# A change to a kernel

A Trainium2 kernel in Tile for eight cores. Each change is traced through the code before it is run; then its result is given, and at the end why.

## The inputs

From the reference program:

~~~python
kernel_name = 'mk_adj_ffn_d1_adj_r2_f8a32e'
_drawn_inputs = setup_float32
def setup_float32(seed: int=0):
    np.random.seed(seed)
    _w = jnp.asarray
    def _rec_inputs():
        import jax
        import jax.numpy as jnp
        _gk = jax.random.key(0)
        x = -0.0005207 + 1.001 * jax.random.normal(jax.random.fold_in(_gk, 1), (2048, 128), jnp.float32)
        _a = jax.random.bernoulli(jax.random.fold_in(_gk, 2), 0.00390625, (2048, 2048))
        _a = jnp.logical_or(_a, jnp.swapaxes(_a, -1, -2))
        _a = jnp.logical_or(_a, jnp.eye(2048, dtype=bool))
        _af = _a.astype(jnp.float32)
        _af = _af * jax.random.uniform(jax.random.fold_in(_gk, 3), (2048, 2048), jnp.float32, 0.05, 1)
        adj = _af
        return (x, adj)
    x, adj = _rec_inputs()
    def _L0_gnn_setup():
        import jax, jax.numpy as jnp
        import numpy as np
        key = jax.random.key(0)
        k1, k2, k3, k4 = jax.random.split(key, 4)
        N, F_in, F_out = (4096, 128, 128)
        x = jax.random.normal(k1, (N, F_in), dtype=jnp.float32)
        adj = jax.random.uniform(k2, (N, N), dtype=jnp.float32)
        lim = 1.0 / np.sqrt(F_in)
        W = jax.random.uniform(k3, (F_out, F_in), dtype=jnp.float32, minval=-lim, maxval=lim)
        b = jax.random.uniform(k4, (F_out,), dtype=jnp.float32, minval=-lim, maxval=lim)
        return {'x': x, 'adj': adj, 'W': W, 'b': b}
    _L0_gnn_all = _L0_gnn_setup()
    _L0_gnn_in = {k: v for k, v in _L0_gnn_all.items() if k in ('W', 'b')}
    del _L0_gnn_all
    def _L0_ffn_setup():
        import jax, jax.numpy as jnp
        import numpy as np
        D_MODEL = 128
        N_EXPERTS = 16
        HIDDEN = 256
        SCALE = 0.02
        key = jax.random.key(0)
        ks = jax.random.split(key, 5)
        x = jax.random.normal(ks[0], (4, 4096, D_MODEL), dtype=jnp.float32)
        gate_w = jax.random.normal(ks[1], (D_MODEL, N_EXPERTS), dtype=jnp.float32) * SCALE
        gate_b = jnp.zeros((N_EXPERTS,), dtype=jnp.float32)
        w1 = jax.random.normal(ks[2], (N_EXPERTS, D_MODEL, HIDDEN), dtype=jnp.float32) * SCALE
        w2 = jax.random.normal(ks[3], (N_EXPERTS, D_MODEL, HIDDEN), dtype=jnp.float32) * SCALE
        w3 = jax.random.normal(ks[4], (N_EXPERTS, HIDDEN, D_MODEL), dtype=jnp.float32) * SCALE
        return {'x': x, 'gate_w': gate_w, 'gate_b': gate_b, 'w1': w1, 'w2': w2, 'w3': w3}
    _L0_ffn_all = _L0_ffn_setup()
    _L0_ffn_in = {k: v for k, v in _L0_ffn_all.items() if k in ('gate_w', 'gate_b', 'w1', 'w2', 'w3')}
    del _L0_ffn_all
    return {'x': x, 'adj': adj, 'L0_gnn_W': _L0_gnn_in['W'], 'L0_gnn_b': _L0_gnn_in['b'], 'L0_ffn_gate_w': _L0_ffn_in['gate_w'], 'L0_ffn_gate_b': _L0_ffn_in['gate_b'], 'L0_ffn_w1': _L0_ffn_in['w1'], 'L0_ffn_w2': _L0_ffn_in['w2'], 'L0_ffn_w3': _L0_ffn_in['w3']}
def setup_float32(seed=0):
    import zlib
    import numpy as np
    out = dict(_drawn_inputs(seed))
    spreads = {'L0_ffn_gate_b': (0.0, 0.8)}
    factors = {'L0_ffn_gate_w': 8.0, 'L0_ffn_w1': 8.0, 'L0_ffn_w2': 8.0, 'L0_ffn_w3': 8.0}
    for name, (base, spread) in spreads.items():
        noise = np.random.default_rng([zlib.crc32(name.encode()), seed]).standard_normal(out[name].shape)
        drawn = base * np.exp(spread * noise) if base else spread * noise
        out[name] = jnp.asarray(drawn.astype(out[name].dtype))
    for name, factor in factors.items():
        out[name] = (out[name] * factor).astype(out[name].dtype)
    return out
def setup_inputs():
    return {k: jnp.asarray(v).astype(jnp.bfloat16) for k, v in setup_float32(0).items()}
~~~

## The kernel

This version passes the check below. Lines that stand in the diff are not repeated here, as marked.

~~~python
import concourse.bass as bass
import concourse.tile as tile
from concourse import mybir
F32 = mybir.dt.float32
BF16 = mybir.dt.bfloat16
F16 = mybir.dt.float16
# ... lines 7 to 14 stand in the diff
    W, b = ins["L0_gnn_W"], ins["L0_gnn_b"]
    gw, gb = ins["L0_ffn_gate_w"], ins["L0_ffn_gate_b"]
# ... lines 17 to 269 stand in the diff
            (recv,) = cc.sems
            inc = cc.remote_dma_broadcast_einops(og[:], obf, remote_sem=recv, repeat="R p f -> S p R f")
            cc.wait_inc(recv, inc, acquire=[og[:]])
        nc.sync.dma_start(out=out.rearrange("(r p t) d -> p r (t d)", r=8, t=2), in_=og[:])
~~~

## The check

Each version is built for the chip and then run in the instruction-level simulator with its race detector on. The run must end, and the outputs must be finite and agree with the reference within bounds. A version can fail by a data race, a semaphore race, a deadlock, NaN or inf, wrong values, a read of memory that it has not written, or a refusal by the build. The simulator fills memory that was never written with NaN and refuses most reads of bytes that still belong to an earlier tile. Tile gives a tile its slot at its first write; tiles of one tag take their slots in the order in which the code first writes them, while other ready work may be reordered; a deadlock over slots is found when the kernel is built. The race detector takes semaphore waits and drains, with what follows from them, as order. Queue order serves between TensorE's matmuls and transposes, except in the row-tile case below; on another engine it does not order a compute instruction's write after an earlier compute instruction's read, whatever the distance. It also counts as data races, when nothing orders them, two engines on one PSUM bank and 32-partition quadrant, reads included; two matmuls from different row tiles of one tiling mode into one bank and quadrant; and two Pool instructions in which different Q7 cores both read or both write the same 16 partitions, the cores being counted from each operand's start partition. A wait on an engine's compute instruction covers its earlier compute instructions. Most reads of SBUF or PSUM bytes last written under another tensor's name are refused, padding included.

## Change 1, to the kernel above

~~~diff
--- before.py
+++ after.py
@@ -7,8 +7,10 @@
 ALU = mybir.AluOpType
 ACT = mybir.ActivationFunctionType
 AX = mybir.AxisListType
+ET = mybir.EngineType
 def input_shard_spec():
-    return {"adj": (("core_a", "core_b", "hbm"), None)}
+    own = ("core_a", "core_b", "hbm")
+    return {"adj": (own, None), "x": (own, None)}
 def kernel(tc, ins, outs):
     nc = tc.nc
     x, adj = ins["x"], ins["adj"]
@@ -17,253 +19,276 @@
     w1, w2, w3 = ins["L0_ffn_w1"], ins["L0_ffn_w2"], ins["L0_ffn_w3"]
     out = outs[0]
     E = 16
+    WA, WB, WC, WD, WE, WF = 0, 0, 0, 0, 0, 0
     from contextlib import ExitStack
     ctx = ExitStack()
     with ctx:
         cp = ctx.enter_context(tc.sbuf_pool(name="cp", bufs=1))
         wk = ctx.enter_context(tc.sbuf_pool(name="wk", bufs=4))
-        pid = nc.scalar.partition_id()
+        pp = ctx.enter_context(tc.psum_pool(name="pp", bufs=1))
+        ctx.enter_context(tc.manual_schedule(engines={ET.PE, ET.Activation, ET.DVE, ET.Pool, ET.SP}))
         x_own = cp.tile([128, 2, 128], BF16, name="x_own")
-        nc.scalar.dma_start(out=x_own[:], in_=x[bass.ds(pid * 256, 256), :].rearrange("(p t) d -> p t d", t=2))
+        nc.sync.dma_start(out=x_own[:], in_=x.rearrange("(p t) d -> p t d", t=2))
         adjv = adj.rearrange("(p t) j -> p t j", t=2)
+        chunks = [(0, 0, 1024), (0, 1024, 1024), (1, 0, 1024), (1, 1024, 512), (1, 1536, 512)]
         adj_sb = []
-        for h in range(2):
-            for t in range(2):
-                a = cp.tile([128, 1024], BF16, name=f"adj{h}{t}")
-                nc.sync.dma_start(out=a[:], in_=adjv[:, t, h * 1024:(h + 1) * 1024])
-                adj_sb.append(a)
+        for t, o, n in chunks:
+            a = cp.tile([128, n], BF16, name=f"adj{t}{o}")
+            nc.sync.dma_start(out=a[:], in_=adjv[:, t, o:o + n])
+            adj_sb.append(a)
         W_sb = cp.tile([128, 128], BF16, name="W_sb")
-        nc.gpsimd.dma_start(out=W_sb[:], in_=W[:, :])
-        b_bc = cp.tile([128, 128], BF16, name="b_bc")
-        nc.gpsimd.dma_start(out=b_bc[:], in_=b[None, :].to_broadcast([128, 128]) if len(b.shape) == 1 else b)
+        nc.scalar.dma_start(out=W_sb[:], in_=W[:, :])
+        b_row = cp.tile([1, 128], BF16, name="b_row")
+        nc.scalar.dma_start(out=b_row[:], in_=b[None, :])
+        nc.scalar.preload_act_table(ACT.Silu)
         gw_sb = cp.tile([128, E], BF16, name="gw_sb")
-        nc.gpsimd.dma_start(out=gw_sb[:], in_=gw[:, :])
-        gb_sb = cp.tile([1, E], BF16, name="gb_sb")
-        nc.gpsimd.dma_start(out=gb_sb[:], in_=gb[None, :])
-        x_sb = cp.tile([128, 8, 2, 128], BF16, name="x_sb")
-        xv = x.rearrange("(r p t) d -> p r t d", r=8, t=2)
-        for h in range(2):
-            nc.sync.dma_start(out=x_sb[:, 4 * h:4 * h + 4], in_=xv[:, 4 * h:4 * h + 4])
+        nc.sync.dma_start(out=gw_sb[:], in_=gw[:, :])
+        gb_bc = cp.tile([128, E], BF16, name="gb_bc")
+        nc.sync.dma_start(out=gb_bc[:], in_=gb[None, :].to_broadcast([128, E]))
         w1_sb = [cp.tile([128, 4, 256], BF16, name=f"w1_{q}") for q in range(4)]
         w2_sb = [cp.tile([128, 4, 256], BF16, name=f"w2_{q}") for q in range(4)]
         w3_sb = [cp.tile([128, 4, 2, 128], BF16, name=f"w3_{q}") for q in range(4)]
         w1v = w1.rearrange("e d h -> d e h")
         w2v = w2.rearrange("e d h -> d e h")
         w3v = w3.rearrange("e (p k) o -> p e k o", k=2)
+        nc.sync.dma_start(out=w1_sb[0][:], in_=w1v[:, 0:4])
+        nc.sync.dma_start(out=w2_sb[0][:], in_=w2v[:, 0:4])
+        late = []
+        idb = cp.tile([128, 128], BF16, name="idb")
+        nc.gpsimd.memset(idb[:], 1.0)
+        nc.gpsimd.affine_select(out=idb[:], in_=idb[:], pattern=[[-1, 128]], compare_op=ALU.is_equal, fill=0.0, base=0, channel_multiplier=1)
+        id16 = cp.tile([128, 128], F16, name="id16")
+        nc.gpsimd.tensor_copy(out=id16[:], in_=idb[:])
+        neghalf = cp.tile([128, 4], F32, name="neghalf")
+        nc.gpsimd.memset(neghalf[:], -0.5)
+        idf = cp.tile([128, 128], F32, name="idf")
+        nc.gpsimd.tensor_copy(out=idf[:], in_=idb[:])
+        cen = cp.tile([128, 128], F32, name="cen")
+        nc.gpsimd.tensor_scalar(out=cen[:], in0=idf[:], scalar1=-1.0 / 128, scalar2=None, op0=ALU.add)
+        iota = cp.tile([128, E], F32, name="iota")
+        nc.gpsimd.iota(iota[:], pattern=[[1, E]], base=0, channel_multiplier=0, allow_small_or_imprecise_dtypes=True)
+        one_r = cp.tile([1, 128], BF16, name="one_r")
+        nc.gpsimd.memset(one_r[:], 1.0)
+        st = cp.tile([128, 2, 6], F32, name="st")
+        mv = cp.tile([128, 2, 2], F32, name="mv")
+        rst = cp.tile([128, 2], F32, name="rst")
+        xh = cp.tile([128, 2, 128], F16, name="xh")
+        xhT = cp.tile([128, 2, 128], F16, name="xhT")
+        WT = cp.tile([128, 128], BF16, name="WT")
+        sm = cp.tile([128, 2, 128], F32, name="sm")
+        adjT = cp.tile([128, 2, 16, 128], BF16, name="adjT")
+        degp = cp.tile([128, 5], F32, name="degp")
+        degt = cp.tile([128, 1], F32, name="degt")
+        deg = cp.tile([128, 2], F32, name="deg")
+        m0 = cp.tile([128, 2], F32, name="m0")
+        dv0 = cp.tile([128, 2], F32, name="dv0")
+        dfin = cp.tile([128, 2], F32, name="dfin")
+        zo = [cp.tile([128, 128], F16, name=f"zo{t}") for t in range(2)]
+        zg = [cp.tile([128, 8, 128], F16, name=f"zg{t}") for t in range(2)]
+        xr = cp.tile([128, 2, 128], F32, name="xr")
+        x1 = cp.tile([128, 2, 128], F32, name="x1")
+        junk2 = cp.tile([128, 1024], BF16, name="junk2")
+        junk = cp.tile([128, 1024], BF16, name="junk")
+        def rowsum(c):
+            nc.vector.tensor_scalar(out=junk[:, 0:chunks[c][2]], in0=adj_sb[c][:], scalar1=1.0, scalar2=0.0, op0=ALU.mult, op1=ALU.add, accum_out=degp[:, c:c + 1])
+        def adj_tr(c):
+            t, o, n = chunks[c]
+            ps = pp.tile([128, n // 128, 128], BF16, name="tps", tag="T", bufs=2)
+            for k in range(n // 128):
+                c0 = (k // 2) * 256 + k % 2
+                nc.tensor.transpose(ps[:, k], adj_sb[c][:, c0:c0 + 255:2], idb[:])
+            return ps, adjT[:, t, o // 128:(o + n) // 128]
+        def zprime(t):
+            nc.vector.tensor_scalar(out=m0[:, t:t + 1], in0=deg[:, t:t + 1], scalar1=0.0, scalar2=32.0, op0=ALU.not_equal, op1=ALU.mult)
+            nc.vector.tensor_scalar(out=sm[:, t], in0=so[:, t], scalar1=m0[:, t:t + 1], scalar2=None, op0=ALU.mult)
+        def zscale(t):
+            nc.vector.scalar_tensor_tensor(out=zo[t][:], in0=dv0[:, t:t + 1].to_broadcast([128, 128]), scalar=3.0e38, in1=sm[:, t], op0=ALU.min, op1=ALU.mult)
+        wz = cp.tile([128, 512], BF16, name="wz")
+        nc.vector.memset(wz[:], 0.0)
+        wps_ = pp.tile([128, 512], F32, name="warm", tag="O", bufs=1)
+        def warm(n, cols=512):
+            for _ in range(n):
+                nc.tensor.matmul(wps_[:, 0:cols], lhsT=wz[:, 0:128], rhs=wz[:, 0:cols], start=True, stop=True)
+        warm(WA)
+        wps = pp.tile([128, 128], BF16, name="wps", tag="H2", bufs=3)
+        nc.tensor.transpose(wps[:], W_sb[:], idb[:])
+        nc.scalar.copy(out=WT[:], in_=wps[:])
+        for t in range(2):
+            nc.vector.bn_stats(out=st[:, t], in_=x_own[:, t])
+        for t in range(2):
+            nc.vector.bn_aggr(out=mv[:, t], in_=st[:, t])
+        nc.vector.tensor_scalar(out=rst[:], in0=mv[:, :, 1], scalar1=1e-5, scalar2=None, op0=ALU.add)
+        nc.gpsimd.tensor_tensor(out=rst[:], in0=rst[:], in1=neghalf[:, 0:2], op=ALU.pow)
+        nc.scalar.activation(out=junk2[:], in_=adj_sb[0][:], func=ACT.Copy, accum_out=degp[:, 0:1])
+        for t in range(2):
+            nc.vector.tensor_scalar(out=xh[:, t], in0=x_own[:, t], scalar1=mv[:, t, 0:1], scalar2=rst[:, t:t + 1], op0=ALU.subtract, op1=ALU.mult)
+        ps0, dst0 = adj_tr(0)
+        xps = pp.tile([128, 2, 128], F16, name="xps", tag="H2", bufs=3)
+        for t in range(2):
+            nc.tensor.transpose(xps[:, t], xh[:, t], id16[:])
+        nc.scalar.copy(out=xhT[:], in_=xps[:])
+        nc.scalar.copy(out=dst0, in_=ps0[:])
+        rowsum(1)
+        nc.vector.scalar_tensor_tensor(out=deg[:, 0:1], in0=degp[:, 0:1], scalar=1.0, in1=degp[:, 1:2], op0=ALU.add, op1=ALU.add)
+        warm(WB)
+        ps, dst = adj_tr(1)
+        nc.scalar.copy(out=dst, in_=ps[:])
+        so = pp.tile([128, 2, 128], F32, name="so", tag="H2", bufs=3)
+        nc.tensor.matmul(so[:], lhsT=one_r[:], rhs=b_row.unsqueeze(1).to_broadcast([1, 2, 128]), start=True, stop=False)
+        for t in range(2):
+            nc.tensor.matmul(so[:, t], lhsT=xhT[:, t], rhs=WT[:], start=False, stop=t == 1)
+        gw32 = cp.tile([128, E], F32, name="gw32")
+        nc.scalar.copy(out=gw32[:], in_=gw_sb[:])
+        rowsum(2)
+        with tc.collective(replica_groups=[list(range(8))], shared_outs=[zg[0][:], zg[1][:]], sems=2) as cc:
+            s0, s1 = cc.sems
+            nc.gpsimd.tensor_tensor(out=dv0[:, 0:1], in0=deg[:, 0:1], in1=neghalf[:, 0:1], op=ALU.pow)
+            zprime(0)
+            warm(WC)
+            ps, dst = adj_tr(2)
+            nc.scalar.copy(out=dst, in_=ps[:])
+            rowsum(3)
+            nc.vector.scalar_tensor_tensor(out=degt[:], in0=degp[:, 2:3], scalar=1.0, in1=degp[:, 3:4], op0=ALU.add, op1=ALU.add)
+            rowsum(4)
+            nc.vector.tensor_tensor(out=deg[:, 1:2], in0=degt[:], in1=degp[:, 4:5], op=ALU.add)
+            nc.gpsimd.tensor_tensor(out=dv0[:, 1:2], in0=deg[:, 1:2], in1=neghalf[:, 0:1], op=ALU.pow)
+            zscale(0)
+            zprime(1)
+            zscale(1)
+            ps3, dst3 = adj_tr(3)
+            ps4, dst4 = adj_tr(4)
+            nc.vector.tensor_copy(out=dst3, in_=ps3[:])
+            nc.vector.tensor_copy(out=dst4, in_=ps4[:])
+            i0 = cc.remote_dma_broadcast_einops(zg[0][:], zo[0][:], remote_sem=s0, repeat="R p f -> S p R f")
+            i1 = cc.remote_dma_broadcast_einops(zg[1][:], zo[1][:], remote_sem=s1, repeat="R p f -> S p R f")
+            cc.wait_inc(s0, i0, acquire=[zg[0][:]])
+            cc.wait_inc(s1, i1, acquire=[zg[1][:]])
+        gps = pp.tile([128, E], F32, name="gps", tag="H2", bufs=3)
+        nc.tensor.matmul(gps[:], lhsT=cen[:], rhs=gw32[:], start=True, stop=True)
+        gwc = cp.tile([128, E], F32, name="gwc")
+        nc.scalar.copy(out=gwc[:], in_=gps[:])
+        warm(WD)
+        for t in range(2):
+            nc.vector.scalar_tensor_tensor(out=dfin[:, t:t + 1], in0=dv0[:, t:t + 1], scalar=3.0e38, in1=m0[:, t:t + 1], op0=ALU.min, op1=ALU.mult)
+            nc.vector.tensor_scalar(out=dfin[:, t:t + 1], in0=dfin[:, t:t + 1], scalar1=1.0 / 1024, scalar2=None, op0=ALU.mult)
+            nc.vector.scalar_tensor_tensor(out=xr[:, t], in0=zo[t][:], scalar=dfin[:, t:t + 1], in1=x_own[:, t], op0=ALU.mult, op1=ALU.add)
+        ag = [pp.tile([128, 128], F32, name=f"ag{t}", tag="H1", bufs=2) for t in range(2)]
+        for tj in range(2):
+            for t in range(2):
+                for r in range(8):
+                    mm = nc.tensor.matmul(ag[t][:], lhsT=adjT[:, t, 2 * r + tj], rhs=zg[tj][:, r], start=tj == 0 and r == 0, stop=tj == 1 and r == 7)
+                    if tj == 1 and t == 0 and r == 0:
+                        gate_mm = mm
         for q in range(4):
             s = slice(4 * q, 4 * q + 4)
-            nc.sync.dma_start(out=w1_sb[q][:], in_=w1v[:, s])
-            nc.sync.dma_start(out=w2_sb[q][:], in_=w2v[:, s])
-            nc.sync.dma_start(out=w3_sb[q][:], in_=w3v[:, s])
-        idf = cp.tile([128, 128], F32, name="idf")
-        nc.gpsimd.memset(idf[:], 1.0)
-        nc.gpsimd.affine_select(out=idf[:], in_=idf[:], pattern=[[-1, 128]], compare_op=ALU.is_equal, fill=0.0, base=0, channel_multiplier=1)
-        idb = cp.tile([128, 128], BF16, name="idb")
-        nc.gpsimd.tensor_copy(out=idb[:], in_=idf[:])
-        neghalf = cp.tile([128, 4], F32, name="neghalf")
-        nc.gpsimd.memset(neghalf[:], -0.5)
-        ones32 = cp.tile([1, 128], F32, name="ones32")
-        nc.gpsimd.memset(ones32[:], 1.0)
-        iota4 = cp.tile([128, 4, 32], F32, name="iota4")
-        nc.gpsimd.iota(iota4[:], pattern=[[4, 4], [1, 32]], base=0, channel_multiplier=0, allow_small_or_imprecise_dtypes=True)
-        nc.gpsimd.memset(iota4[:, :, 4:32], -1.0)
-        selv = cp.tile([128, 4, 128], BF16, name="selv")
-        nc.gpsimd.memset(selv[:], 1.0)
-        for g in range(4):
-            nc.gpsimd.affine_select(out=selv[32 * g:32 * g + 32], in_=selv[32 * g:32 * g + 32], pattern=[[-1, 4], [0, 128]], compare_op=ALU.is_equal, fill=0.0, base=0, channel_multiplier=1)
-        gw32 = cp.tile([128, E], F32, name="gw32")
-        nc.gpsimd.tensor_copy(out=gw32[:], in_=gw_sb[:])
-        gb32 = cp.tile([1, E], F32, name="gb32")
-        nc.gpsimd.tensor_copy(out=gb32[:], in_=gb_sb[:])
-        st = cp.tile([128, 2, 6], F32, name="st")
-        mv = cp.tile([128, 2, 2], F32, name="mv")
-        for t in range(2):
-            nc.vector.bn_stats(out=st[:, t], in_=x_own[:, t])
-            nc.vector.bn_aggr(out=mv[:, t], in_=st[:, t])
-        rst = cp.tile([128, 2], F32, name="rst")
-        nc.vector.tensor_scalar(out=rst[:], in0=mv[:, :, 1], scalar1=1e-5, scalar2=None, op0=ALU.add)
-        nc.gpsimd.tensor_tensor(out=rst[:], in0=rst[:], in1=neghalf[:, 0:2], op=ALU.pow)
-        wm = cp.tile([128, 1], F32, name="wm")
-        nc.vector.tensor_reduce(out=wm[:], in_=W_sb[:], axis=AX.X, op=ALU.add)
-        nc.vector.tensor_scalar(out=wm[:], in0=wm[:], scalar1=1.0 / 128, scalar2=None, op0=ALU.mult)
-        Wc32 = cp.tile([128, 128], F32, name="Wc32")
-        nc.vector.tensor_scalar(out=Wc32[:], in0=W_sb[:], scalar1=wm[:], scalar2=None, op0=ALU.subtract)
-        WT = cp.tile([128, 2, 128], BF16, name="WT")
-        adjT = cp.tile([128, 2, 16, 128], BF16, name="adjT")
-        xT = cp.tile([128, 16, 128], BF16, name="xT")
-        xTo = cp.tile([128, 2, 128], BF16, name="xTo")
-        zs = cp.tile([128, 16, 129], F16, name="zs")
-        degp = cp.tile([128, 2, 2], F32, name="degp")
-        junk = cp.tile([128, 1024], BF16, name="junk")
-        xr = cp.tile([128, 2, 128], F32, name="xr")
-        x1 = cp.tile([128, 2, 128], F32, name="x1")
-        with tc.psum_pool(name="pa", bufs=1) as pa:
-            wps = pa.tile([128, 512], F32, name="wps", tag="small")
-            nc.tensor.transpose(wps[:, 0:128], Wc32[:], idf[:])
-            nc.vector.tensor_copy(out=WT[:, 0], in_=wps[:, 0:128])
-            nc.vector.tensor_tensor(out=WT[:, 1], in0=wps[:, 0:128], in1=WT[:, 0], op=ALU.subtract)
-            for c in range(4):
-                h, t = c // 2, c % 2
-                if t == 0:
-                    nc.vector.tensor_reduce(out=degp[:, t, h:h + 1], in_=adj_sb[c][:], axis=AX.X, op=ALU.add)
-                else:
-                    nc.scalar.activation(out=junk[:], in_=adj_sb[c][:], func=ACT.Copy, accum_out=degp[:, t, h:h + 1])
-            deg = cp.tile([128, 2], F32, name="deg")
-            nc.vector.scalar_tensor_tensor(out=deg[:], in0=degp[:, :, 0], scalar=1.0, in1=degp[:, :, 1], op0=ALU.add, op1=ALU.add)
-            dv0 = cp.tile([128, 2], F32, name="dv0")
-            nc.gpsimd.tensor_tensor(out=dv0[:], in0=deg[:], in1=neghalf[:, 0:2], op=ALU.pow)
-            nc.vector.tensor_scalar(out=dv0[:], in0=dv0[:], scalar1=3.0e38, scalar2=None, op0=ALU.min)
-            dinv = cp.tile([128, 2], F32, name="dinv")
-            nc.vector.scalar_tensor_tensor(out=dinv[:], in0=deg[:], scalar=0.0, in1=dv0[:], op0=ALU.not_equal, op1=ALU.mult)
-            pay = cp.tile([128, 2, 2], F32, name="pay")
-            nc.vector.tensor_scalar(out=pay[:, 1], in0=dinv[:], scalar1=32.0, scalar2=None, op0=ALU.mult)
-            nc.vector.tensor_tensor(out=pay[:, 0], in0=pay[:, 1], in1=rst[:], op=ALU.mult)
-            pps = pa.tile([4, 128], F32, name="pps", tag="small")
-            nc.tensor.transpose(pps[:], pay.rearrange("p a t -> p (a t)"), idf[:])
-            prow = cp.tile([4, 128], F32, name="prow")
-            nc.vector.tensor_copy(out=prow[:], in_=pps[:])
-            rrow = cp.tile([32, 128], F32, name="rrow")
-            with tc.collective(replica_groups=[list(range(8))], shared_outs=[rrow[:]], sems=1) as cc:
-                (recv,) = cc.sems
-                inc = cc.remote_dma_broadcast_einops(rrow[:], prow[:], remote_sem=recv, repeat="R p f -> S (R p) f")
-                cc.wait_inc(recv, inc, acquire=[rrow[:]])
-            for c in range(4):
-                h, t = c // 2, c % 2
-                ps = pa.tile([128, 8, 128], BF16, name="tps", tag="tps", bufs=2)
-                for k in range(8):
-                    r, tt = k // 2, k % 2
-                    o = r * 256 + tt
-                    nc.tensor.transpose(ps[:, k], adj_sb[c][:, o:o + 255:2], idb[:])
-                dst = adjT[:, t, 8 * h:8 * h + 8]
-                if c % 2 == 0:
-                    nc.scalar.copy(out=dst, in_=ps[:])
-                else:
-                    nc.vector.tensor_copy(out=dst, in_=ps[:])
-            ps = pa.tile([128, 2, 128], BF16, name="ops", tag="tps", bufs=2)
-            for t in range(2):
-                nc.tensor.transpose(ps[:, t], x_own[:, t], idb[:])
-            nc.vector.tensor_copy(out=xTo[:], in_=ps[:])
-            so = pa.tile([128, 2, 128], F32, name="so", tag="small")
-            for t in range(2):
-                nc.tensor.matmul(so[:, t], lhsT=xTo[:, t], rhs=WT[:, 0], start=True, stop=False)
-                nc.tensor.matmul(so[:, t], lhsT=xTo[:, t], rhs=WT[:, 1], start=False, stop=True)
-            dd = cp.tile([128, 2], F32, name="dd")
-            nc.vector.tensor_tensor(out=dd[:], in0=dinv[:], in1=dinv[:], op=ALU.mult)
-            dinv32 = cp.tile([128, 2], F32, name="dinv32")
-            nc.vector.tensor_scalar(out=dinv32[:], in0=dinv[:], scalar1=1.0 / 32, scalar2=None, op0=ALU.mult)
-            for t in range(2):
-                nc.vector.scalar_tensor_tensor(out=xr[:, t], in0=so[:, t], scalar=rst[:, t:t + 1], in1=b_bc[:], op0=ALU.mult, op1=ALU.add)
-                nc.vector.scalar_tensor_tensor(out=xr[:, t], in0=xr[:, t], scalar=dd[:, t:t + 1], in1=x_own[:, t], op0=ALU.mult, op1=ALU.add)
-            sps = []
-            for h in range(2):
-                ps = pa.tile([128, 8, 128], BF16, name="xps", tag="tps", bufs=2)
-                for k in range(8):
-                    nc.tensor.transpose(ps[:, k], x_sb[:, 4 * h + k // 2, k % 2], idb[:])
-                if h == 0:
-                    nc.scalar.copy(out=xT[:, 0:8], in_=ps[:])
-                else:
-                    nc.vector.tensor_copy(out=xT[:, 8:16], in_=ps[:])
-            for q in range(4):
-                sp = pa.tile([128, 4, 128], F32, name=f"sp{q}")
-                sps.append(sp)
-                for k in range(4):
-                    jt = 4 * q + k
-                    nc.tensor.matmul(sp[:, k], lhsT=xT[:, jt], rhs=WT[:, 0], start=True, stop=False)
-                    nc.tensor.matmul(sp[:, k], lhsT=xT[:, jt], rhs=WT[:, 1], start=False, stop=True)
-            cps = pa.tile([128, 8, 2, 2], F32, name="cps", tag="small")
-            nc.tensor.transpose(cps.rearrange("p r a t -> p (r a t)"), rrow[:], idf[0:32, 0:32])
-            ca = cp.tile([128, 8, 2, 2], F32, name="ca")
-            nc.vector.tensor_copy(out=ca[:], in_=cps[:])
-            zv = zs.rearrange("p (r t) d -> p r t d", t=2)
-            nc.vector.tensor_copy(out=zv[:, :, :, 128], in_=ca[:, :, 1, :])
-            for q in range(4):
-                if q % 2 == 0:
-                    nc.vector.tensor_tensor(out=zv[:, 2 * q:2 * q + 2, :, 0:128], in0=sps[q].rearrange("p (r t) d -> p r t d", t=2),
-                                            in1=ca[:, 2 * q:2 * q + 2, 0, :].unsqueeze(3).to_broadcast([128, 2, 2, 128]), op=ALU.mult)
-                else:
-                    for k in range(4):
-                        r, t = 2 * q + k // 2, k % 2
-                        nc.scalar.activation(out=zs[:, 4 * q + k, 0:128], in_=sps[q][:, k], func=ACT.Copy, scale=ca[:, r, 0, t:t + 1])
-            for t in range(2):
-                ag = pa.tile([128, 129], F32, name=f"ag{t}", tag="tps", bufs=2)
-                for jt in range(16):
-                    nc.tensor.matmul(ag[:], lhsT=adjT[:, t, jt], rhs=zs[:, jt], start=jt == 0, stop=jt == 15)
-                tmp = wk.tile([128, 128], F32, name="tmp")
-                tcol = wk.tile([128, 1], F32, name="tcol")
-                nc.vector.tensor_copy(out=tcol[:], in_=ag[:, 128:129])
-                nc.vector.scalar_tensor_tensor(out=tmp[:], in0=b_bc[:], scalar=tcol[:], in1=ag[:, 0:128], op0=ALU.mult, op1=ALU.add)
-                nc.vector.scalar_tensor_tensor(out=x1[:, t], in0=tmp[:], scalar=dinv32[:, t:t + 1], in1=xr[:, t], op0=ALU.mult, op1=ALU.add)
-        pb = ctx.enter_context(tc.psum_pool(name="pb", bufs=1))
+            if q:
+                late.append(nc.sync.dma_start(out=w1_sb[q][:], in_=w1v[:, s]))
+                late.append(nc.sync.dma_start(out=w2_sb[q][:], in_=w2v[:, s]))
+            late.append(nc.sync.dma_start(out=w3_sb[q][:], in_=w3v[:, s]))
+        tc.add_manual_dep(late[0].ins, gate_mm.ins.name, mybir.DependencyInfo(mybir.DependencyClass.Sync, mybir.DependencyReason.DATA), reason="weights after the exchange")
         st2 = cp.tile([128, 2, 6], F32, name="st2")
         mv2 = cp.tile([128, 2, 2], F32, name="mv2")
         rs2 = cp.tile([128, 2], F32, name="rs2")
-        xn = cp.tile([128, 2, 128], F32, name="xn")
-        xnps = pb.tile([128, 2, 128], F32, name="xnps", tag="g", bufs=2)
-        for t in range(2):
+        xnb = cp.tile([128, 2, 128], BF16, name="xnb")
+        xnT = cp.tile([128, 256], BF16, name="xnT")
+        x1T = cp.tile([128, 2, 128], F32, name="x1T")
+        lgs = cp.tile([128, 2, E], F32, name="lgs")
+        m8 = cp.tile([128, 2, 8], F32, name="m8")
+        i8 = cp.tile([128, 2, 8], mybir.dt.uint32, name="i8")
+        x1ps = pp.tile([128, 2, 128], F32, name="x1ps", tag="H2", bufs=3)
+        xnps = pp.tile([128, 2, 128], BF16, name="xnps", tag="T", bufs=2)
+        lg = pp.tile([128, 2, E], F32, name="lg", tag="H2", bufs=3)
+        for t in range(2):
+            nc.vector.scalar_tensor_tensor(out=x1[:, t], in0=ag[t][:], scalar=dfin[:, t:t + 1], in1=xr[:, t], op0=ALU.mult, op1=ALU.add)
             nc.vector.bn_stats(out=st2[:, t], in_=x1[:, t])
             nc.vector.bn_aggr(out=mv2[:, t], in_=st2[:, t])
             nc.vector.tensor_scalar(out=rs2[:, t:t + 1], in0=mv2[:, t, 1:2], scalar1=1e-5, scalar2=None, op0=ALU.add)
             nc.gpsimd.tensor_tensor(out=rs2[:, t:t + 1], in0=rs2[:, t:t + 1], in1=neghalf[:, 0:1], op=ALU.pow)
-            nc.vector.tensor_scalar(out=xn[:, t], in0=x1[:, t], scalar1=mv2[:, t, 0:1], scalar2=rs2[:, t:t + 1], op0=ALU.subtract, op1=ALU.mult)
-            nc.tensor.transpose(xnps[:, t], xn[:, t], idf[:])
-        xnT = cp.tile([128, 256], BF16, name="xnT")
-        xnT32 = cp.tile([128, 256], F32, name="xnT32")
-        nc.scalar.copy(out=xnT[:], in_=xnps.rearrange("p t n -> p (t n)"))
-        nc.vector.tensor_copy(out=xnT32[:], in_=xnps.rearrange("p t n -> p (t n)"))
-        dT = pb.tile([128, 256], F32, name="dT", tag="g", bufs=2)
-        for t in range(2):
-            lg = pb.tile([128, E], F32, name="lg", tag="g", bufs=2)
-            nc.tensor.matmul(lg[:], lhsT=ones32[:], rhs=gb32[:], start=True, stop=False)
-            nc.tensor.matmul(lg[:], lhsT=xnT32[:, t * 128:(t + 1) * 128], rhs=gw32[:], start=False, stop=True)
-            lgs = wk.tile([128, E], F32, name="lgs")
-            nc.vector.tensor_copy(out=lgs[:], in_=lg[:])
-            m8 = wk.tile([128, 8], F32, name="m8")
-            i8 = wk.tile([128, 8], mybir.dt.uint32, name="i8")
-            nc.vector.max(out=m8[:], in_=lgs[:])
-            nc.vector.max_index(out=i8[:], in_max=m8[:], in_values=lgs[:])
-            idxf = wk.tile([128, 2], F32, name="idxf")
-            nc.vector.tensor_copy(out=idxf[:], in_=i8[:, 0:2])
-            df = wk.tile([128, 1], F32, name="df")
-            nc.vector.tensor_tensor(out=df[:], in0=m8[:, 0:1], in1=m8[:, 1:2], op=ALU.subtract)
-            th = wk.tile([128, 1], F32, name="th")
-            nc.scalar.activation(out=th[:], in_=df[:], func=ACT.Tanh, scale=0.5)
-            pp = wk.tile([128, 2], F32, name="pp")
-            nc.vector.tensor_scalar(out=pp[:, 0:1], in0=th[:], scalar1=0.5, scalar2=0.5, op0=ALU.mult, op1=ALU.add)
-            nc.vector.tensor_scalar(out=pp[:, 1:2], in0=th[:], scalar1=-0.5, scalar2=0.5, op0=ALU.mult, op1=ALU.add)
-            for s in range(2):
-                dm = wk.tile([128, 128], BF16, name="dm")
-                nc.vector.tensor_scalar(out=dm[:], in0=iota4.rearrange("p g k -> p (g k)"), scalar1=idxf[:, s:s + 1], scalar2=pp[:, s:s + 1], op0=ALU.is_equal, op1=ALU.mult)
-                nc.tensor.matmul(dT[:, t * 128:(t + 1) * 128], lhsT=dm[:], rhs=idb[:], start=s == 0, stop=s == 1)
-        dTs = cp.tile([128, 256], BF16, name="dTs")
-        nc.scalar.copy(out=dTs[:], in_=dT[:])
-        x2 = cp.tile([128, E, 256], BF16, name="x2")
-        for k in range(4):
-            for g in range(4):
-                e = 4 * g + k
-                db = pb.tile([128, 256], F32, name="db", tag="g", bufs=2)
-                nc.tensor.matmul(db[:], lhsT=selv[32 * g:32 * g + 32, k], rhs=dTs[32 * g:32 * g + 32], start=True, stop=True, tile_position=(32 * g, 0))
-                nc.vector.tensor_tensor(out=x2[:, e], in0=db[:], in1=xnT[:], op=ALU.mult)
-        oacc = [pb.tile([128, 128], F32, name=f"oacc{t}") for t in range(2)]
-        order = [4 * g + k for k in range(4) for g in range(4)]
-        order = list(range(E))
-        for n, e in enumerate(order):
+            warm(WE)
+            nc.tensor.transpose(x1ps[:, t], x1[:, t], idf[:])
+            nc.scalar.copy(out=x1T[:, t], in_=x1ps[:, t])
+        for t in range(2):
+            warm(WF)
+            nc.tensor.matmul(lg[:, t], lhsT=x1T[:, t], rhs=gwc[:], start=True, stop=True)
+            nc.vector.tensor_scalar(out=xnb[:, t], in0=x1[:, t], scalar1=mv2[:, t, 0:1], scalar2=rs2[:, t:t + 1], op0=ALU.subtract, op1=ALU.mult)
+            nc.tensor.transpose(xnps[:, t], xnb[:, t], idb[:])
+            nc.scalar.copy(out=xnT[:, t * 128:(t + 1) * 128], in_=xnps[:, t])
+        for t in range(2):
+            nc.vector.scalar_tensor_tensor(out=lgs[:, t], in0=lg[:, t], scalar=rs2[:, t:t + 1], in1=gb_bc[:], op0=ALU.mult, op1=ALU.add)
+            nc.vector.max(out=m8[:, t], in_=lgs[:, t])
+        df = cp.tile([128, 2], F32, name="df")
+        nc.vector.tensor_tensor(out=df[:], in0=m8[:, :, 0], in1=m8[:, :, 1], op=ALU.subtract)
+        th = cp.tile([128, 2], F32, name="th")
+        nc.scalar.activation(out=th[:], in_=df[:], func=ACT.Tanh, scale=0.5)
+        for t in range(2):
+            nc.vector.max_index(out=i8[:, t], in_max=m8[:, t], in_values=lgs[:, t])
+        idxf = cp.tile([128, 2, 2], F32, name="idxf")
+        nc.vector.tensor_copy(out=idxf[:], in_=i8[:, :, 0:2])
+        eq = cp.tile([128, 2, 2, E], F32, name="eq")
+        eqs = cp.tile([128, 2, E], F32, name="eqs")
+        eqd = cp.tile([128, 2, E], F32, name="eqd")
+        disp = cp.tile([128, 2, E], F32, name="disp")
+        nc.vector.tensor_tensor(out=eq.rearrange("p t s e -> p (t s) e"), in0=iota.unsqueeze(1).to_broadcast([128, 4, E]), in1=idxf.rearrange("p t s -> p (t s)").unsqueeze(2).to_broadcast([128, 4, E]), op=ALU.is_equal)
+        nc.vector.tensor_tensor(out=eqd[:], in0=eq[:, :, 0], in1=eq[:, :, 1], op=ALU.subtract)
+        nc.vector.tensor_tensor(out=eqs[:], in0=eq[:, :, 0], in1=eq[:, :, 1], op=ALU.add)
+        for t in range(2):
+            nc.vector.scalar_tensor_tensor(out=disp[:, t], in0=eqd[:, t], scalar=th[:, t:t + 1], in1=eqs[:, t], op0=ALU.mult, op1=ALU.add)
+        dg = [cp.tile([128, 2, 2, 128], BF16, name=f"dg{p}") for p in range(8)]
+        x2 = [cp.tile([128, 2, 2, 128], BF16, name=f"x2_{p}") for p in range(8)]
+        for t in range(2):
+            for j in range(2):
+                nc.vector.tensor_scalar(out=dg[0][:, t, j], in0=idb[:], scalar1=disp[:, t, j:j + 1], scalar2=None, op0=ALU.mult)
+        for p in range(1, 8):
+            nc.gpsimd.affine_select(out=dg[p][:], in_=disp[:, :, 2 * p:2 * p + 2].unsqueeze(3).to_broadcast([128, 2, 2, 128]), pattern=[[0, 2], [0, 2], [-1, 128]], compare_op=ALU.is_equal, fill=0.0, base=0, channel_multiplier=1)
+        oacc = pp.tile([128, 2, 128], F32, name="oacc", tag="O", bufs=1)
+        s_sb, hd_sb = {}, {}
+        def h1_step(e):
             q, k = e // 4, e % 4
-            h1 = pb.tile([128, 2, 256], F32, name="h1", tag="h1", bufs=2)
+            h1 = pp.tile([128, 2, 256], F32, name="h1", tag="H1", bufs=2)
             for hh in range(2):
                 nc.tensor.matmul(h1[:, hh], lhsT=w1_sb[q][:, k, hh:256:2], rhs=xnT[:], start=True, stop=True)
-            s = wk.tile([128, 2, 256], BF16, name="s")
+            s = wk.tile([128, 2, 256], BF16, name="s", bufs=8)
             nc.scalar.activation(out=s[:], in_=h1[:], func=ACT.Silu)
-            h2 = pb.tile([128, 2, 256], F32, name="h2", tag="h2", bufs=2)
+            s_sb[e] = s
+        def x2_step(p):
+            xp = pp.tile([128, 2, 2, 128], F32, name="xp", tag="T", bufs=2)
+            for t in range(2):
+                nc.tensor.matmul(xp[:, t], lhsT=xnb[:, t], rhs=dg[p][:, t], start=True, stop=True)
+            nc.scalar.copy(out=x2[p][:], in_=xp[:])
+        def h2_step(e):
+            q, k = e // 4, e % 4
+            h2 = pp.tile([128, 2, 256], F32, name="h2", tag="H2", bufs=3)
             for hh in range(2):
-                nc.tensor.matmul(h2[:, hh], lhsT=w2_sb[q][:, k, hh:256:2], rhs=x2[:, e], start=True, stop=True)
-            hd = wk.tile([128, 2, 256], BF16, name="hd")
-            nc.vector.tensor_tensor(out=hd[:], in0=h2[:], in1=s[:], op=ALU.mult)
+                nc.tensor.matmul(h2[:, hh].rearrange("p (t n) -> p t n", t=2), lhsT=w2_sb[q][:, k, hh:256:2], rhs=x2[e // 2][:, :, e % 2], start=True, stop=True)
+            hd = wk.tile([128, 2, 256], BF16, name="hd", bufs=6)
+            nc.vector.tensor_tensor(out=hd[:], in0=h2[:], in1=s_sb[e][:], op=ALU.mult)
+            hd_sb[e] = hd
+        def w3_step(e):
+            q, k = e // 4, e % 4
             for t in range(2):
                 for hh in range(2):
-                    nc.tensor.matmul(oacc[t][:], lhsT=hd[:, hh, t * 128:(t + 1) * 128], rhs=w3_sb[q][:, k, hh], start=n == 0 and hh == 0, stop=n == E - 1 and hh == 1)
+                    nc.tensor.matmul(oacc[:, t], lhsT=hd_sb[e][:, hh, t * 128:(t + 1) * 128], rhs=w3_sb[q][:, k, hh], start=e == 0 and hh == 0 and t == 0, stop=e == E - 1 and hh == 1 and t == 1)
+        L = 5
+        LAG = 2
+        for e in range(L):
+            h1_step(e)
+        x2_step(0)
+        h1_step(L)
+        x2_step(1)
+        h1_step(L + 1)
+        for e in range(E):
+            h2_step(e)
+            if e + L + 2 < E:
+                h1_step(e + L + 2)
+            if e % 2 == 1 and e // 2 + 2 < 8:
+                x2_step(e // 2 + 2)
+            if e >= LAG:
+                w3_step(e - LAG)
+        for e in range(E - LAG, E):
+            w3_step(e)
         ob = cp.tile([128, 2, 128], BF16, name="ob")
         for t in range(2):
-            nc.vector.tensor_tensor(out=ob[:, t], in0=oacc[t][:], in1=x1[:, t], op=ALU.add)
+            nc.vector.scalar_tensor_tensor(out=ob[:, t], in0=oacc[:, t], scalar=0.5, in1=x1[:, t], op0=ALU.mult, op1=ALU.add)
         og = cp.tile([128, 8, 256], BF16, name="og")
         obf = ob.rearrange("p t d -> p (t d)")
         with tc.collective(replica_groups=[list(range(8))], shared_outs=[og[:]], sems=1) as cc:
~~~

### Trace

1. The hunks in order.
 - Shard spec: `x` becomes the core's 256 rows; `partition_id` goes.
 - Pools: `pp` holds tags T (2), O (1), H2 (3) and H1 (2). `manual_schedule` covers five engines.
 - Loads: adj in five chunks; `b_row` and `gb_bc` are new; the full `x_sb` goes.
 - Constants: `id16`, `idf`, `cen`, `iota`, `one_r`, and `warm` with all counts 0.
 - Layer 1: each core computes its own z and sends it through `zg[0]`, `zg[1]` with two semaphores.
 - Late weights hang on `gate_mm`.
 - Router: centred gate weights and a doubled dispatch.
 - Experts: `dg`, `x2`, a lagged pipeline, and one `oacc` bank.

2. PSUM space. T 2 + O 1 + H2 3 + H1 2 = 8 banks. The largest tiles are `tps` 8·128·2 = 2048 bytes, `xp` 4·128·4 = 2048, `wps_` 512·4 = 2048, and `h1` and `h2` 2·256·4 = 2048. Each fits one bank, so all eight banks are used and none is exceeded. `wps_` is never written because every `warm` count is 0, so it takes no slot at a first write; `oacc` is the first real user of O.

3. Does the sharded x have the right shape? `x.rearrange("(p t) d -> p t d", t=2)` on 256 rows gives [128,2,128], matching `x_own`. Row 2p+t of core r is global row 256r+2p+t. No remaining line reads x of another core.

4. Adjacency indices. Chunk 0, k=0: columns 0,2,..,254 go to slot 0; k=1: 1,..,255 go to slot 1. Chunk (1,1536,512), k=3: c0 = 257, stop 512, last column 511; slot 12+3 = 15, so r=7, tj=1. Use: `lhsT=adjT[:, t, 2 * r + tj], rhs=zg[tj][:, r]`, rows 256r+2p+tj. These agree. Slots 0–15 are written for both t (8+8, and 8+4+4), so all of `adjT` is written before its reads.

5. Degrees. Column 0 of `degp` comes from the Scalar accumulator and 1–4 from `rowsum`. Row t=0 sums columns 0 and 1 plus 1; t=1 sums 2 and 3 plus 1, then adds 4. All accumulators are F32. `junk` and `junk2` are only overwritten, and no line reads them.

6. Layer algebra. `so` is b + LN(x)·Wᵀ: the first matmul writes both halves from `one_r` and `b_row`, and the next two add to written columns. `zo` = min(dv0)·32·so. `dfin` = 32·dinv/1024 = dinv/32. So `xr` = x + dinv²·so, and `x1` adds dinv·adj·(dinv·so). The old code had the same sum, with the bias carried through its column 128. Dropping W's centring is sound because `xh` now subtracts the mean itself. F16 against BF16 operands appear in `so` and `ag`; the passing code also multiplied BF16 `adjT` by F16 `zs`.

7. K=1 then K=128 into the `so` bank: is that a row-tile clash? Both start at partition 0. The check counts different row tiles of one tiling mode; a one-row operand and a full-array operand are not two row tiles of one mode.

8. Collective. `s0` and `s1` each serve one broadcast and one wait, so no wait is met by the other's increments. `zg[0]` and `zg[1]` are distinct, named in `shared_outs` and acquired. The repeat form equals that of `og`, which is [128,8,256] from [128,256]; here it is [128,8,128] from [128,128]. `zo` is written by Vector before the sends and only read afterwards.

9. Deadlock over slots under fixed order?
 - T: ps0, ps1, ps2, ps3, ps4. ps3 needs Scalar's copy of ps1, and ps4 that of ps2; both are written earlier. Vector's two copies follow both transposes, and neither transpose waits on Vector.
 - H2: wps, xps, so, gps, x1ps, lg. gps needs the WT copy, x1ps the xhT copy, lg `zprime(1)`. All stand earlier.
 - H1: ag0, ag1, h1(0) and on. h1(0) needs `x1[:, 0]`, h1(2) needs silu 0.
 Every wait points backwards in the code, so the written order is itself a valid run.

10. The manual edge. `late[0]` is the w3 load of q=0, tied to `gate_mm`. If the load waits for the matmul, the matmul stands earlier and needs no late weight. If the edge ran the other way, the load has no input that PE supplies, so SP could still issue it. Neither reading closes a cycle. `h1_step(0)` to `(3)` use the early `w1_sb[0]`; e=4 waits for the late w1.

11. Router. `gps` = cenᵀ·gw, and `cen` is symmetric, so logits are rs2·(x1·gwc)+gb, equal to LN(x1)·gw+gb. `disp` = (eq0−eq1)·th + eq0+eq1 = (1+th) or (1−th), twice the softmax weight. h2 is linear in it and silu uses unscaled `xnT`; the final `scalar=0.5` removes the factor.

12. `lg[:, 1]` and `xp[:, 1]` start a second group in a bank holding a finished one. The Trainium skill's page on PSUM states that a first-matmul flag clears bits, not data, so finished halves stand. Scalar reads of `x1ps[:, 0]` against the transpose into `x1ps[:, 1]` share a bank; Tile orders same-bank pairs of two engines within a tensor.

13. `oacc`. e=0, t=0, hh=0 starts; t=0, hh=1 adds. t=1, hh=0 has start False: its columns' bits were cleared by the first matmul and not set since, so it overwrites. Middle e=7 adds to both halves. The last matmul is t=1, hh=1 of e=15. This is the idiom in the Trainium skill's PSUM page: flag only the first matmul in a bank, disjoint columns later. No NaN enters from stale data.

14. Dispatch. `affine_select` keeps p−m = 0, giving `dg[p][tok,t,j,m]` = disp on the diagonal. `xp[:, t]` = xnbᵀ·dg is [d, j, tok]. `x2[e // 2][:, :, e % 2]` is [d, t, tok], matching h2 viewed as (t n). Pool reads SBUF only, from partition 0. F32 in and BF16 out on `affine_select`: the Trainium skill does not say whether that pair is refused.

15. Rotation. Before the loop, s 0–6 are live. e=0: h2(0), then h1(7) takes the eighth buffer; e=1: h1(8) needs s(0), read in h2(0). e=8 issues h1(15), the last. hd(6) needs w3(0), issued at e=2. x2 steps: e=1 makes p=2, e=11 makes p=7, and h2(14) comes later. xp2 needs xp0's copy, done.

16. Weighing. No access without a writer and no wait on later code was found. The riskiest new access is `oacc[:, 1]` with start False; `start=e == 0 and hh == 0 and t == 0` on the same bank closes it. Residual doubt lies in builder rules for `affine_select` dtypes, the unwritten `wps_`, and F16 rounding near routing ties. The forecast is a pass.

Verdict before the run: it passes the check (chance of passing: 82 in 100).

### Result

The version passed the check.

## Why change 1 passed

A near version read memory that it had not written, or went out of bounds:

~~~text
concourse.bass_interp.WorkerFailure: Worker process crashed during simulation: 1 (exit code 1), 2 (exit code 1), 3 (exit code 1), 4 (exit code 1), 5 (exit code 1), 6 (exit code 1), 7 (exit code 1), 8 (exit code 1)
Worker 1 raised RuntimeError: Attempt to read data for sbuf tensor dv0_167 (id: 47) accessed memory that's uninitialized
(The other workers' errors are in this exception's `raised`, and on stderr.)
~~~

From that version to this one (the hunks that bear on the fault; 4 others are left out):

~~~diff
--- before.py
+++ after.py
@@ -111,50 +120,53 @@
         nc.vector.tensor_scalar(out=rst[:], in0=mv[:, :, 1], scalar1=1e-5, scalar2=None, op0=ALU.add)
         nc.gpsimd.tensor_tensor(out=rst[:], in0=rst[:], in1=neghalf[:, 0:2], op=ALU.pow)
-        rowsum(0)
+        nc.scalar.activation(out=junk2[:], in_=adj_sb[0][:], func=ACT.Copy, accum_out=degp[:, 0:1])
         for t in range(2):
             nc.vector.tensor_scalar(out=xh[:, t], in0=x_own[:, t], scalar1=mv[:, t, 0:1], scalar2=rst[:, t:t + 1], op0=ALU.subtract, op1=ALU.mult)
-        ps, dst = adj_tr(0)
-        nc.scalar.copy(out=dst, in_=ps[:])
+        ps0, dst0 = adj_tr(0)
         xps = pp.tile([128, 2, 128], F16, name="xps", tag="H2", bufs=3)
         for t in range(2):
             nc.tensor.transpose(xps[:, t], xh[:, t], id16[:])
         nc.scalar.copy(out=xhT[:], in_=xps[:])
+        nc.scalar.copy(out=dst0, in_=ps0[:])
         rowsum(1)
+        nc.vector.scalar_tensor_tensor(out=deg[:, 0:1], in0=degp[:, 0:1], scalar=1.0, in1=degp[:, 1:2], op0=ALU.add, op1=ALU.add)
+        warm(WB)
         ps, dst = adj_tr(1)
         nc.scalar.copy(out=dst, in_=ps[:])
         so = pp.tile([128, 2, 128], F32, name="so", tag="H2", bufs=3)
-        for t in range(2):
-            nc.tensor.matmul(so[:, t], lhsT=xhT[:, t], rhs=WT[:], start=True, stop=False)
-            nc.tensor.matmul(so[:, t], lhsT=one_r[:], rhs=b_row[:], start=False, stop=True)
+        nc.tensor.matmul(so[:], lhsT=one_r[:], rhs=b_row.unsqueeze(1).to_broadcast([1, 2, 128]), start=True, stop=False)
+        for t in range(2):
+            nc.tensor.matmul(so[:, t], lhsT=xhT[:, t], rhs=WT[:], start=False, stop=t == 1)
         gw32 = cp.tile([128, E], F32, name="gw32")
         nc.scalar.copy(out=gw32[:], in_=gw_sb[:])
+        rowsum(2)
+        with tc.collective(replica_groups=[list(range(8))], shared_outs=[zg[0][:], zg[1][:]], sems=2) as cc:
+            s0, s1 = cc.sems
+            nc.gpsimd.tensor_tensor(out=dv0[:, 0:1], in0=deg[:, 0:1], in1=neghalf[:, 0:1], op=ALU.pow)
+            zprime(0)
+            warm(WC)
+            ps, dst = adj_tr(2)
+            nc.scalar.copy(out=dst, in_=ps[:])
+            rowsum(3)
+            nc.vector.scalar_tensor_tensor(out=degt[:], in0=degp[:, 2:3], scalar=1.0, in1=degp[:, 3:4], op0=ALU.add, op1=ALU.add)
+            rowsum(4)
+            nc.vector.tensor_tensor(out=deg[:, 1:2], in0=degt[:], in1=degp[:, 4:5], op=ALU.add)
+            nc.gpsimd.tensor_tensor(out=dv0[:, 1:2], in0=deg[:, 1:2], in1=neghalf[:, 0:1], op=ALU.pow)
+            zscale(0)
+            zprime(1)
+            zscale(1)
+            ps3, dst3 = adj_tr(3)
+            ps4, dst4 = adj_tr(4)
+            nc.vector.tensor_copy(out=dst3, in_=ps3[:])
+            nc.vector.tensor_copy(out=dst4, in_=ps4[:])
+            i0 = cc.remote_dma_broadcast_einops(zg[0][:], zo[0][:], remote_sem=s0, repeat="R p f -> S p R f")
+            i1 = cc.remote_dma_broadcast_einops(zg[1][:], zo[1][:], remote_sem=s1, repeat="R p f -> S p R f")
+            cc.wait_inc(s0, i0, acquire=[zg[0][:]])
+            cc.wait_inc(s1, i1, acquire=[zg[1][:]])
         gps = pp.tile([128, E], F32, name="gps", tag="H2", bufs=3)
         nc.tensor.matmul(gps[:], lhsT=cen[:], rhs=gw32[:], start=True, stop=True)
         gwc = cp.tile([128, E], F32, name="gwc")
         nc.scalar.copy(out=gwc[:], in_=gps[:])
-        rowsum(2)
-        nc.vector.scalar_tensor_tensor(out=deg[:, 0:1], in0=degp[:, 0:1], scalar=1.0, in1=degp[:, 1:2], op0=ALU.add, op1=ALU.add)
-        nc.gpsimd.tensor_tensor(out=dv0[:, 0:1], in0=deg[:, 0:1], in1=neghalf[:, 0:1], op=ALU.pow)
-        ps, dst = adj_tr(2)
-        nc.scalar.copy(out=dst, in_=ps[:])
-        rowsum(3)
-        nc.vector.scalar_tensor_tensor(out=degt[:], in0=degp[:, 2:3], scalar=1.0, in1=degp[:, 3:4], op0=ALU.add, op1=ALU.add)
-        rowsum(4)
-        nc.vector.tensor_tensor(out=deg[:, 1:2], in0=degt[:], in1=degp[:, 4:5], op=ALU.add)
-        zprime(0)
-        zscale(0)
-        zprime(1)
-        zscale(1)
-        ps3, dst3 = adj_tr(3)
-        nc.scalar.copy(out=dst3, in_=ps3[:])
-        ps4, dst4 = adj_tr(4)
-        with tc.collective(replica_groups=[list(range(8))], shared_outs=[zg[0][:], zg[1][:]], sems=2) as cc:
-            s0, s1 = cc.sems
-            nc.gpsimd.tensor_tensor(out=dv0[:, 1:2], in0=deg[:, 1:2], in1=neghalf[:, 0:1], op=ALU.pow)
-            i0 = cc.remote_dma_broadcast_einops(zg[0][:], zo[0][:], remote_sem=s0, repeat="R p f -> S p R f")
-            i1 = cc.remote_dma_broadcast_einops(zg[1][:], zo[1][:], remote_sem=s1, repeat="R p f -> S p R f")
-            cc.wait_inc(s0, i0, acquire=[zg[0][:]])
-            cc.wait_inc(s1, i1, acquire=[zg[1][:]])
-        nc.vector.tensor_copy(out=dst4, in_=ps4[:])
+        warm(WD)
         for t in range(2):
             nc.vector.scalar_tensor_tensor(out=dfin[:, t:t + 1], in0=dv0[:, t:t + 1], scalar=3.0e38, in1=m0[:, t:t + 1], op0=ALU.min, op1=ALU.mult)
~~~

The easiest break was in `dv0[:, 1:2]`, the second half's inverse square root. Pool writes it with `ALU.pow`; `zscale(1)` then reads it on Vector through `in0=dv0[:, t:t + 1].to_broadcast([128, 128])`. The two columns have separate writers, so the write of `dv0[:, 0:1]` covers nothing for the second.

The near version called `zscale(0)`, `zprime(1)` and `zscale(1)` before opening the collective, and wrote `dv0[:, 1:2]` only inside it, above `i0`. In code order the read stood before its only writer. Dependencies follow traced order, so `zscale(1)` had nothing to wait for. The message fits: "Attempt to read data for sbuf tensor dv0_167 (id: 47) accessed memory that's uninitialized". It names no instruction, but `zscale(1)` is the only read of that column ahead of its writer.

Here the order is `rowsum(4)`, the `deg[:, 1:2]` add, the `pow` into `dv0[:, 1:2]`, then `zscale(0)`, `zprime(1)` and `zscale(1)`, and only then both sends. The deciding rule, from the check's text and the message, is that bytes must be written before they are read. `deg[:, 0:1]` and `dv0[:, 0:1]` also precede `zscale(0)`, and `zo` is filled before `i0` and `i1`.

On a chip. No chip run of this version is shown, and a pass in the simulator leaves that open.

The trace in hindsight. The forecast was right. No step places the `pow` into `dv0[:, 1:2]` against `zscale(1)`: step 6 uses "min(dv0)" as a value, step 8 checks only that `zo` precedes the sends, and step 16's "No access without a writer" has no `dv0` check behind it. The pass was reached with that risk unexamined, while `oacc[:, 1]` was named as riskiest; step 13 closes that one properly.

Recounted and correct: step 2's eight banks, step 4's last column 511 and slot 15, step 15's seven live `s` tiles. The run settles the doubts on `affine_select` dtypes, the unwritten `wps_` and F16 rounding for this check. Step 9's fixed order under `manual_schedule` and step 10's edge direction were partly assumed.

To carry over. When per-column work is split over two engines and moved around a collective block, list each column's writer and check that it stands in the code before every reader of that column.
